# A change to a kernel

A Trainium2 kernel in raw Bass. Each change is traced through the code before it is run; then its result is given, and at the end why.

## The inputs

From the reference program:

~~~python
kernel_name = 'mk_macaron_d2_jaxref_r8_782ae7'
~~~

The reference program's inputs, by name, type and shape:

~~~text
L0_attn_hidden_states: float32 [1, 1024, 256]
L0_attn_Wq: float32 [256, 256]
L0_attn_Wk: float32 [256, 256]
L0_attn_Wv: float32 [256, 256]
L0_attn_Wo: float32 [256, 256]
L0_attn_learnable_bias: float32 [32, 128]
L0_attn_softmax_offset: float32 [32]
L0_ffn_gate_cp: float32 [2033]
L0_ffn_up_cp: float32 [2033]
L0_ffn_down_cp: float32 [2033]
L1_attn_w_q: float32 [256, 2048]
L1_attn_w_kv: float32 [256, 1024]
L1_attn_w_dense: float32 [2048, 256]
L1_ffn_w_gate_up: float32 [2048, 256]
L1_ffn_w_proj: float32 [256, 1024]
~~~

## The kernel

This version passes the check below. Parts that the changes do not touch are left out, as marked.

~~~python
from contextlib import ExitStack
import numpy as np
import concourse.bass as bass
from concourse import mybir
F32 = mybir.dt.float32
F32R = mybir.dt.float32r
BF16 = mybir.dt.bfloat16
F16 = mybir.dt.float16
U8 = mybir.dt.uint8
U32 = mybir.dt.uint32
ALU = mybir.AluOpType
ACT = mybir.ActivationFunctionType
AX_X = mybir.AxisListType.X
P = 128
S = 1024
D = 256
TB = S // P
KT = D // P
HALF = 512
INTER = 1024
MT = INTER // P
LN_EPS = 1e-5
RMS_EPS = float(np.finfo(np.float32).eps)
BIG = float(2.0 ** 100)
# ... lines 25 to 30 left out
ROWS = 96
# ... lines 32 to 38 left out
NW = INTER * D
NCHUNK = NW // P
SEG_ROWS = 32
def spline_grid():
# ... lines 43 to 46 left out
    in_next = i.reshape(NCHUNK, P) > first[:, None]
    assert (i.reshape(NCHUNK, P) - first[:, None]).max() == 1
    return first, f0, in_next
def round12(a):
    b = np.asarray(a, np.float32).view(np.uint32).astype(np.uint64)
    return ((b + 0x7FF + ((b >> 12) & 1)) & 0xFFFFF000).astype(np.uint32).view(np.float32)
def shape_constants():
# ... lines 54 to 56 left out
    g = np.zeros((2, 4, 4, NCHUNK))
# ... lines 58 to 63 left out
    gtab = np.tile(g.reshape(SEG_ROWS, NCHUNK), (3, 1)).astype(np.float32)
    u = np.arange(P) * ((NCTRL - 1.0) / (NW - 1.0))
    basis = np.zeros((2, SEG_ROWS, P), np.float32)
# ... lines 67 to 71 left out
    lo = round12(basis - hi)
    btab = np.concatenate([hi, hi, lo], axis=1).transpose(1, 0, 2).reshape(ROWS, 2 * P).copy()
    mask = in_next.T.astype(np.uint8)
    mask_in = mask.reshape(P, INTER, KT).transpose(0, 2, 1).reshape(P, NCHUNK)
    mask_dn = mask.reshape(P, D, MT).transpose(0, 2, 1).reshape(P, NCHUNK)
# ... lines 77 to 86 left out
    causal = np.where(np.arange(P)[:, None] >= np.arange(P)[None, :], 0.0, -BIG).astype(np.float32)
    mask_in, mask_dn = (np.ascontiguousarray(v).view(np.uint32) for v in (mask_in, mask_dn))
    return {"c_gtab": gtab, "c_btab": btab, "c_mask_in": mask_in, "c_mask_dn": mask_dn,
            "c_rope": rope, "c_ident": ident, "c_causal": causal}
def control_rows():
    first, _, _ = spline_grid()
    row = np.arange(SEG_ROWS)
# ... lines 94 to 97 left out
def build(nc, a):
    ctx = ExitStack()
    with ctx:
        def sem(name):
            return ctx.enter_context(nc.semaphore(name))
        class Zone:
            def __init__(self, at):
                self.at = at
            def __call__(self, name, shape, dt):
                n = 1
                for d in shape[1:]:
                    n *= d
                t = nc.alloc_sbuf_tensor_at(name, shape, dt, offset=self.at)
                self.at += -(-n * element_bytes(dt) // 32) * 32
                return t
        with ExitStack() as named:
            bank = [named.enter_context(nc.psum_tensor(f"bank{i}", [P, HALF], F32))[:, :] for i in range(8)]
        pair = [ctx.enter_context(nc.psum_tensor(f"pair{i}", [P, 2 * HALF], F32)) for i in range(2)]
        keep = Zone(16512)
        X = keep("X", [P, TB, D], F32)
        xn = keep("xn", [P, TB, D], F32)
        ln_zone = keep.at
        lnH = keep("lnH", [P, KT, S], F32R)
        lnL = keep("lnL", [P, KT, S], F32R)
# ... lines 122 to 133 left out
        zone_a = keep.at
        za = Zone(zone_a)
        W0 = za("W0", [P, 3, 2, KT * INTER], F32R)
        zone_z = za.at
        za = Zone(zone_a)
        WQ1 = za("WQ1", [P, 2, KT, H1 * DH], F32R)
        WKV1 = za("WKV1", [P, 2, KT, 2 * GR * DH], F32R)
        assert za.at <= zone_z
        z = Zone(zone_z)
        WGU1 = z("WGU1", [P, KT, 2 * INTER], F32R)
        WD1 = z("WD1", [P, MT, D], F32R)
        WO1 = z("WO1", [P, 2, H1, D], F32R)
        zone_f = z.at
        z = Zone(zone_f)
        NHR = 3
        sil = z("sil", [P, 2, HALF], F32)
        hf = z("hf", [P, 2, HALF], F32)
# ... lines 151 to 156 stand in the diff
        QN = 1024
        QC = QN // QG
        q_raw = z("q_raw", [P, 2, QN], F32)
        q_w = z("q_w", [P, 2, QN], BF16)
        q_abs = z("q_abs", [P, QN], BF16)
        q_hi = z("q_hi", [P, QN], BF16)
        q_lo = z("q_lo", [P, QN], BF16)
        q_keep = z("q_keep", [P, 6, QN], BF16)
        q_sum = z("q_sum", [P, QC], F32)
        q_s = z("q_s", [P, QC], BF16)
        q_t = z("q_t", [P, 2, QC], F32)
        assert z.at <= 229344, z.at
        z = Zone(zone_q)
        w_raw = z("w_raw", [P, 2, 2048], F32)
# ... lines 171 to 178 stand in the diff
        btabR = z("btabR", [ROWS, 2 * P], F32R)
        mask_in = z("mask_in", [P, NCHUNK // 4], U32)
# ... lines 181 to 187 stand in the diff
        V32 = z("V32", [P, 2, TB, GH, 32], F32)
        QX = z("QX", [P, TB, GH, ROWS], BF16)
        KX = z("KX", [P, TB, GH, ROWS], BF16)
        KT2 = z("KT2", [P, 2, GH, S], BF16)
        stripS = z("stripS", [P, 2, HALF], F32)
        stripT = z("stripT", [P, 2, GH, 2 * P], F32)
        M3 = z("M3", [P, TB, GH, 3], BF16)
        MT3 = z("MT3", [3 * GH, S], BF16)
        oS = z("oS", [P, S], F32)
# ... lines 197 to 202 left out
        WOA = z("WOA", [P, 2, KT, D], F32R)
        zone_pt = z.at
        PT = z("PT", [P, 2, GH, S], F32)
        assert z.at <= 229344, z.at
        z = Zone(zone_pt)
        rope = z("rope", [P, TB, 2, 2, D0], F32)
        WA = z("WA", [P, 2, KT, 3 * D], F32R)
        t1 = z("t1", [P, 2, 2, H0, D0], F32)
        t2 = z("t2", [P, 2, 2, H0, D0], F32)
        assert z.at <= 229344, z.at
        z = Zone(ln_zone)
        QT2 = z("QT2", [P, 2, GH, S], BF16)
        assert z.at <= ln_zone + 16384
        wa_raw = Zone(zone_z)("wa_raw", [P, KT, 4 * D], F32)
        z = Zone(zone_f)
        KH1 = z("KH1", [P, 2, GR, S], F16)
        VH1 = z("VH1", [P, 2, TB, GR * DH], F16)
        QH1 = z("QH1", [P, 2, 2, S], F16)
        P1 = z("P1", [P, 2, S], F32)
        PT1 = z("PT1", [P, 3, 2, S], F16)
        C1 = z("C1", [P, 2, DH], F32)
        CT1 = z("CT1", [P, 2, S], F32R)
        mx1 = z("mx1", [P, 2], F32)
        nm1 = z("nm1", [P, 2], F32)
        den1 = z("den1", [P, 2], F32)
# ... lines 228 to 238 stand in the diff
                     "w1_lo k_mm k_hi k_lo qp qp_hi qp_lo sc sc_mx sc_nm sc_exp tp tp_hi tp_lo pv1 rec_ c1 ct ct_hi ct_lo "
                     "dn dn_acc fin_tr out").split():
            s[name] = sem(name)
        w0_in = [sem(f"w0_in{i}") for i in range(3)]
        xh_in = [sem(f"xh_in{i}") for i in range(2)]
        strip_s = [sem(f"strip_s{i}") for i in range(2)]
        strip_t = [sem(f"strip_t{i}") for i in range(2)]
        quant_in = [sem(f"quant_in{i}") for i in range(2)]
        raw_in = [sem(f"raw_in{i}") for i in range(2)]
# ... lines 248 to 253 stand in the diff
            j0 = max(0, (ib + 1) * P - HALF)
            TILES1.append((ib, 0, j0, (ib + 1) * P - j0))
            for c, j in enumerate(range(0, j0, HALF)):
                TILES1.append((ib, c + 1, j, min(HALF, j0 - j)))
        N1 = len(TILES1)
        def look1_bank(i1):
            n = 5 if i1 < GH * N1 else 2
            return i1 % n, n
        def tiles2(jb):
# ... lines 263 to 272 left out
        def turn(g, slot):
            kind, d, h = TURNS.get(slot, (None, -NG, 0))
# ... lines 275 to 310 left out
        def quant_parts(t):
            n, steps = 2 * 6, 2 * MT - 1
# ... lines 313 to 325 left out
        for n in range(-1, STEPS + 1):
            if q_at(n) is not None:
# ... lines 328 to 340 left out
        block = ctx.enter_context(nc.Block())
        @block.sync
        def _(sp):
            xv = a["hidden"][0].rearrange("(t p) d -> p t d", p=P)
            sp.dma_start(ident, a["c_ident"]).then_inc(s["cst_in"], 16)
            sp.dma_start(causal[:, :], a["c_causal"]).then_inc(s["cst_in"], 16)
            for i in range(2):
                sp.dma_start(X[:, 4 * i:4 * i + 4, :], xv[:, 4 * i:4 * i + 4, :]).then_inc(xh_in[i], 16)
            sp.dma_start(btab[:, :], a["c_btab"]).then_inc(s["sp_gt"], 16)
# ... lines 350 to 363 stand in the diff
            off = a["off"]
            sp.dma_start(offb[:, :], bass.AP(off.tensor, off.offset, [[0, P], [1, H0]])).then_inc(s["off_in"], 16)
            def strip_first(v):
                if v >= 2:
                    sp.wait_ge(s["s1_max"], N1 * (v - 1))
                sp.dma_start(stripS[:, v % 2, HALF - 2 * P:HALF], a["band_rows"][v]).then_inc(strip_s[v % 2], 16)
            def strips_second(g):
                if g >= 2:
                    sp.wait_ge(s["s2_band"], NBAND * (g - 1))
                sp.dma_start(stripT[:, g % 2, :, :], a["band_cols"][GH * g:GH * (g + 1)].rearrange("h p c -> p h c")).then_inc(strip_t[g % 2], 16)
            def maxima_rows(g):
                sp.wait_ge(s["tq_ev"], count_tq(("m", g, 0)))
                if g == 0:
                    sp.wait_ge(s["pool_cst"], 11)
                if g >= 2:
                    sp.wait_ge(s["q_zero"], GH * (g - 1))
                for h in range(GH):
                    sp.dma_start(QT2[ROWS:ROWS + 3, g % 2, h, :], MT3[3 * h:3 * h + 3, :]).then_inc(s["m_in"], 16)
# ... lines 382 to 390 left out
            sp.wait_ge(s["x_new"], 2 * TB)
            for c in range(6):
                if c >= 2:
                    sp.wait_ge(s["q_round"], c - 1)
                if c < 4:
                    src = a["w_gu"][4 * P * c:4 * P * (c + 1), :].rearrange("(b p) d -> p b d", p=P)
                    sp.dma_start(q_raw[:, c % 2, :].rearrange("p (b d) -> p b d", b=4), src).then_inc(quant_in[c % 2], 16)
                else:
                    sp.dma_start(q_raw[:, c % 2, :], a["w_pj"][P * (c - 4):P * (c - 3), :]).then_inc(quant_in[c % 2], 16)
            sp.wait_ge(s["x_new"], 3 * TB)
            for c in range(5):
                if c >= 2:
                    sp.wait_ge(s["w1_lo"], c - 1)
# ... lines 404 to 410 left out
                sp.dma_start(dst, src).then_inc(raw_in[c % 2], 16)
            ov = a["out"][0].rearrange("(t p) d -> p t d", p=P)
            for tb in range(TB):
                sp.wait_ge(s["x_new"], 5 * TB + tb + 1)
                sp.dma_start(ov[:, tb, :], X[:, tb, :]).then_inc(s["out"], 16)
            sp.wait_ge(s["out"], 16 * TB)
        @block.gpsimd
        def _(pool):
            pool.memset(mhalf[:, :], -0.5).then_inc(s["pool_cst"], 1)
            pool.memset(ones[:, :], 1.0).then_inc(s["pool_cst"], 1)
            pool.wait_ge(s["pool_cst"], 2)
# ... lines 422 to 425 left out
            def squares(g):
                for t in range(2 * MT):
                    pool.wait_ge(s["sq"], 2 * MT * g + t + 1)
                    cols = sqa[:, HALF * (t // MT):HALF * (t // MT + 1)]
                    if t % MT == 0:
                        pool.tensor_scalar(cols, sq[:, t % 2, :], 1.0, 0.0, ALU.mult, ALU.add).then_inc(s["sqa"], 1)
                    else:
                        pool.wait_ge(s["sqa"], 2 * MT * g + t)
                        pool.tensor_tensor(cols, cols, sq[:, t % 2, :], ALU.add).then_inc(s["sqa"], 1)
# ... lines 435 to 440 stand in the diff
            pool.memset(MX[:, :, :, :, :], LOWEST).then_inc(s["pool_cst"], 1)
            pool.memset(stripS[:, :, 0:HALF - 2 * P], 0.0).then_inc(s["pool_cst"], 1)
            pool.memset(QX[:, :, :, :], 0.0).then_inc(s["pool_cst"], 1)
            pool.memset(KX[:, :, :, :], 0.0).then_inc(s["pool_cst"], 1)
            pool.wait_ge(s["pool_cst"], 7)
            pool.memset(KT2[ROWS:P, :, :, :], 1.0).then_inc(s["pool_cst"], 1)
            pool.wait_ge(s["v_mm"], TB)
            pool.memset(QT2[ROWS:P, :, :, :], 0.0).then_inc(s["pool_cst"], 1)
            pool.wait_ge(s["pool_cst"], 9)
            for par in range(2):
                pool.memset(V32[:, par, :, :, D0:D0 + 1], 1.0).then_inc(s["pool_cst"], 1)
            pool.wait_ge(s["v9"], TB)
            pool.wait_ge(s["pool_cst"], 11)
            for g in range(NG):
                if g >= 2:
                    pool.wait_ge(s["vst"], g)
                    for h in range(GH):
# ... lines 458 to 460 left out
                        pool.memset(QT2[ROWS:P, g % 2, h, :], 0.0).then_inc(s["q_zero"], 1)
                    pool.wait_ge(s["q_zero"], GH * (g - 1))
                    pool.wait_ge(s["pv"], TB * (g - 1))
                pool.tensor_scalar(V32[:, g % 2, :, :, 0:D0], V9[:, :, GH * g:GH * (g + 1), :], 1.0, 0.0, ALU.mult, ALU.add).then_inc(s["vst"], 1)
            norm(2)
            norm(3)
            squares(0)
            norm(4)
            norm(5)
            squares(1)
        @block.scalar
# ... lines 472 to 488 stand in the diff
                    copy(lnH[:, b % 2, HALF * (b // 2):HALF * (b // 2 + 1)], bank[b]).then_inc(s["ln_hi"], 1)
            def ffn(f, side=None):
                base, g = 2 * MT * f, f - 2
                def finish(tc):
                    act.wait_ge(s["down"], base + MT * (tc + 1))
                    for hh in range(2):
                        copy(OT[:, hh, HALF * tc:HALF * (tc + 1)], bank[2 * tc + hh]).then_inc(s["ot"], 1)
                for t in range(2 * MT + 1):
                    if t < 2 * MT:
                        act.wait_ge(s["gate"], base + t + 1)
# ... lines 499 to 504 stand in the diff
                        if base + u >= NHR:
                            act.wait_ge(s["down"], base + u - NHR + 1)
                        copy(hH[:, (base + u) % NHR, :], hf[:, u % 2, :]).then_inc(s["hhi"], 1)
                        if g >= 0:
# ... lines 509 to 514 stand in the diff
                        side(t)
                finish(1)
            def attention_weights():
                act.wait_ge(s["x_new"], TB)
                act.wait_ge(s["wa_in"], 16)
                copy(WA[:, 0, :, :], wa_raw[:, :, 0:3 * D]).then_inc(s["wa_hi"], 1)
                copy(WOA[:, 0, :, :], wa_raw[:, :, 3 * D:4 * D]).then_inc(s["wa_hi"], 1)
            def qkv():
                for tb in range(TB):
                    act.wait_ge(s["v_mm"], tb + 1)
                    copy(V9[:, tb, :, :].rearrange("p h d -> p (h d)"), bank[2 + tb % 2][:, 0:D]).then_inc(s["v9"], 1)
                    act.wait_ge(s["rt2"], tb + 1)
                    copy(QKP[:, tb, :, :, 0:D0], t1[:, tb % 2, :, :, :]).then_inc(s["p_hi"], 1)
                    act.wait_ge(s["p_r1"], tb + 1)
                    copy(QKP[:, tb, :, :, D0:2 * D0], t2[:, tb % 2, :, :, :]).then_inc(s["p_mid"], 1)
            tqb = bank[5].bitcast(BF16)
            def empty_tq(use):
                kind, g, h = use
                act.wait_ge(s["tq"], count_tq(use))
                if kind == "m":
                    if g:
                        act.wait_ge(s["m_in"], 16 * GH * g)
                    copy(MT3[:, :], tqb[0:3 * GH, :]).then_inc(s["tq_ev"], 1)
                else:
                    copy((KT2 if kind == "k" else QT2)[0:ROWS, g % 2, h, :], tqb[0:ROWS, :]).then_inc(s["tq_ev"], 1)
# ... lines 540 to 572 left out
            def outputs(g):
# ... lines 574 to 576 left out
                for b in range(2):
                    copy(oS[:, HALF * b:HALF * (b + 1)], bank[6 + b]).then_inc(s["acc_ev"], 1)
            def round_chunk(c):
# ... lines 580 to 582 left out
                copy(q_w[:, c % 2, :], q_raw[:, c % 2, :]).then_inc(s["q_round"], 1)
# ... lines 584 to 587 left out
            def quant_out(c):
                act.wait_ge(s["q_tr"], c + 1)
                src = bank[4 + c % 2].bitcast(BF16)
                if c < 4:
                    copy(WGU1[:, :, 4 * P * c:4 * P * (c + 1)], src.rearrange("p (k n) -> p k n", k=2)).then_inc(s["q_ev"], 1)
                else:
                    copy(WD1[:, :, P * (c - 4):P * (c - 3)], src.rearrange("p (k n) -> p k n", k=8)).then_inc(s["q_ev"], 1)
            def grouped():
                for t in range(16):
                    act.wait_ge(s["k_mm"], t + 1)
                    dst = KH1[:, 0, t // 2, HALF * (t % 2):HALF * (t % 2 + 1)] if t < 8 else VH1[:, 0, t - 8, :]
                    copy(dst, bank[t % 4]).then_inc(s["k_hi"], 1)
# ... lines 600 to 607 left out
                for n in range(-1, STEPS + 6):
                    if n >= 6 and (n - 6) % 4 == 3:
# ... lines 610 to 613 left out
                        copy(CT1[:, 0, HALF * (q % 2):HALF * (q % 2 + 1)], bank[7]).then_inc(s["ct_hi"], 1)
                    if 2 <= n <= STEPS + 1:
                        m = n - 2
                        for c in range(1 if block_of(m) < 4 else 2):
# ... lines 618 to 622 left out
                            copy(PT1[:, m % 3, 0, HALF * c:HALF * c + P * nb], bank[4 + at_rt[use] % 2][:, 0:P * nb]).then_inc(s["tp_hi"], 1)
# ... lines 624 to 626 left out
                    if h is not None:
                        for c in range(2):
                            act.wait_ge(s["qp"], 2 * h + c + 1)
                            copy(QH1[:, h % 2, 0, HALF * c:HALF * (c + 1)], bank[4 + at_rt[("q", h, c)] % 2]).then_inc(s["qp_hi"], 1)
            transposed(0)
            splines()
# ... lines 633 to 645 left out
            grouped()
            transposed(6)
            ffn(3)
        @block.tensor
        def _(pe):
            def products(out, lhs, rhs, passes, last_kt=KT, first=True, last=True):
                todo = [(k, l, r) for k in range(last_kt) for l, r in passes]
                for i, (k, l, r) in enumerate(todo):
                    ins = pe.matmul(out, lhs(l, k), rhs(r, k), start=first and i == 0, stop=last and i == len(todo) - 1)
# ... lines 655 to 674 stand in the diff
                    for hh in range(2):
                        for b in range(4):
                            ins = pe.transpose(bank[2 * th + hh][:, P * b:P * (b + 1)], xn[:, 4 * th + b, P * hh:P * (hh + 1)], ident)
                        ins.then_inc(s["ln_tr"], 1)
            def norm(n):
                i = TR_OF_SUB[n]
                transposed(i, s["ln_xn"], (TB * n + 4, TB * n + 8))
            def ffn(f):
                n = SUB_OF_FFN[f]
                base, g = 2 * MT * f, f - 2
# ... lines 685 to 690 stand in the diff
                        if f < 2:
                            def lhs(p, k):
                                return W0[:, m, p, INTER * k + P * mt_:INTER * k + P * (mt_ + 1)]
                        else:
                            def lhs(p, k):
                                return WGU1[:, k, INTER * m + P * mt_:INTER * m + P * (mt_ + 1)]
                        products(bank[b + t % 2], lhs, lambda p, k: ln(p, k, HALF * tc, HALF), passes).then_inc(s[name], 1)
# ... lines 698 to 703 stand in the diff
                            w = W0[:, 2, l, D * k + P * hh:D * k + P * (hh + 1)] if f < 2 else WD1[:, k, P * hh:P * (hh + 1)]
                            ins = pe.matmul(bank[2 * tc + hh], w, (hH if p == 0 else hL)[:, r, :],
                                            start=(k == 0 and i == 0), stop=(k == MT - 1 and i == len(passes) - 1))
                    ins.then_inc(s["down"], 1)
                def back(tc):
                    pe.wait_ge(s["ot"], 4 * f + 2 * tc + 2)
                    for b in range(2):
                        for q in range(2):
                            for hh in range(2):
                                tb = 2 * b + q
                                ins = pe.transpose(bank[2 * tc + b][:, D * q + P * hh:D * q + P * (hh + 1)],
# ... lines 715 to 725 stand in the diff
                        back(0)
                if g >= 0:
                    pe.wait_ge(s["sqa"], 2 * MT * (g + 1))
                    pe.wait_ge(s["silu"], base + 2 * MT)
                    for tb in range(TB):
                        ins = pe.matmul(bank[4][:, tb:tb + 1], sqa[:, P * tb:P * (tb + 1)], ones[:, 0:1], start=True, stop=True)
                    ins.then_inc(s["rs"], 1)
                back(1)
            def qkv():
# ... lines 735 to 744 left out
            def stack(use):
                kind, g, h = use
                wait_tq_bank(pe, use)
                for tb in range(TB):
                    src = {"k": KX[:, tb, h, :], "q": QX[:, tb, h, :], "m": M3[:, tb, :, :].rearrange("p h q -> p (h q)")}[kind]
                    ins = pe.transpose(tqb[0:3 * GH if kind == "m" else ROWS, P * tb:P * (tb + 1)], src, identb[:, :])
                ins.then_inc(s["tq"], 1)
            def look1(g, h, k):
                ib, _, j0, nj = TILES1[k]
                i1 = N1 * (GH * g + h) + k
                if k == 0:
                    pe.wait_ge(s["tq_ev"], count_tq(("q", g, h)))
                    if g == 0 and h == 0:
                        pe.wait_ge(s["pool_cst"], 11)
                    if g >= 2:
                        pe.wait_ge(s["q_zero"], GH * (g - 2) + h + 1)
                to, n = look1_bank(i1)
                if i1 >= n:
                    pe.wait_ge(s["s1_max"], i1 - n + 1)
                pe.matmul(bank[to][:, 0:nj], QT2[:, g % 2, h, P * ib:P * (ib + 1)], KT2[:, g % 2, h, j0:j0 + nj],
# ... lines 765 to 861 left out
            def grouped():
# ... lines 863 to 881 left out
                def scores(n):
                    h, ib = n // TB, block_of(n)
                    to = pair[n % 2]
# ... lines 885 to 888 left out
                    for c in range(1 if ib < 4 else 2):
                        nj = min(HALF, P * (ib + 1) - HALF * c)
                        out = to[:, HALF * c:HALF * c + nj]
# ... lines 892 to 894 left out
                    ins = pe.matmul(to[:, P * ib:P * (ib + 1)], identb[:, :], causalb[:, :], start=False, stop=True, skip_group_check=True)
# ... lines 896 to 903 left out
                for n in range(-1, STEPS + 6):
# ... lines 905 to 908 left out
                    if n >= 0 and q_at(n) is not None:
# ... lines 910 to 941 left out
                for b in range(4):
                    for q in range(2):
                        for hh in range(2):
                            tb = 2 * b + q
                            ins = pe.transpose(bank[b][:, D * q + P * hh:D * q + P * (hh + 1)], ACC1[:, hh, P * ORDER.index(tb):P * (ORDER.index(tb) + 1)], ident)
                    ins.then_inc(s["fin_tr"], 1)
            pe.wait_ge(s["cst_in"], 32)
            norm(0)
            splines()
# ... lines 951 to 959 left out
            pe.wait_ge(s["q_ev"], 6)
            ffn(2)
            norm(4)
            grouped()
            norm(5)
            ffn(3)
        @block.vector
        def _(dve):
            def constants():
# ... lines 969 to 1006 stand in the diff
                        dve.wait_ge(xh_in[h], 16)
                    else:
                        dve.wait_ge(s["x_new"], TB * n)
                    for tb in range(4 * h, 4 * h + 4):
                        dve.bn_stats(stats[:, tb, :], X[:, tb, :]).then_inc(s["ln_stats"], 1)
                    for tb in range(4 * h, 4 * h + 4):
                        dve.wait_ge(s["ln_stats"], TB * n + tb + 1)
                        dve.bn_aggr(mv[:, tb, :], stats[:, tb, :]).then_inc(s["ln_aggr"], 1)
                    dve.wait_ge(s["ln_aggr"], TB * n + 4 * h + 4)
                    dve.tensor_scalar(veps[:, 4 * h:4 * h + 4], mv[:, 4 * h:4 * h + 4, 1], LN_EPS, None, ALU.add).then_inc(s["ln_veps"], 1)
                for h in range(2):
# ... lines 1018 to 1023 stand in the diff
                    dve.wait_ge(s["ln_hi"], 4 * i + b + 1)
                    cols = slice(HALF * (b // 2), HALF * (b // 2 + 1))
                    dve.tensor_tensor(lnL[:, b % 2, cols], bank[b], lnH[:, b % 2, cols].bitcast(F32), ALU.subtract).then_inc(s["ln_lo"], 1)
            def ffn(f, side=None):
                n = SUB_OF_FFN[f]
                base, g = 2 * MT * f, f - 2
                def add_back(tb):
                    out = bank[tb // 2][:, D * (tb % 2):D * (tb % 2 + 1)]
                    dve.scalar_tensor_tensor(out=X[:, tb, :], in0=out, scalar=0.5 if g < 0 else rms_r[:, tb:tb + 1], in1=X[:, tb, :],
                                             op0=ALU.mult, op1=ALU.add).then_inc(s["x_new"], 1)
                for t in range(2 * MT + 1):
                    if t < 2 * MT:
                        dve.wait_ge(s["silu"], base + t + 1)
                        dve.wait_ge(s["up"], base + t + 1)
                        if base + t >= 2:
                            dve.wait_ge(s["hhi"], base + t - 1)
                            dve.wait_ge(s["hlo"], base + t - 1)
# ... lines 1041 to 1050 stand in the diff
                            add_back(tb)
                    if side:
                        side(t)
                if g >= 0:
                    dve.wait_ge(s["rs"], g + 1)
                    dve.tensor_scalar(rms_v[:, :], bank[4][:, 0:TB], 4.0 / INTER, 4.0 * RMS_EPS, ALU.mult, ALU.add).then_inc(s["rms_v"], 1)
                    dve.wait_ge(s["rms_r"], g + 1)
                for tb in range(4 if g < 0 else 0, TB):
                    dve.wait_ge(s["yt"], 4 * f + tb // 2 + 1)
                    add_back(tb)
            def attention_weights():
                for i, (dst, lo, n) in enumerate(((WA, 0, 3 * D), (WOA, 3 * D, D))):
                    dve.wait_ge(s["wa_hi"], i + 1)
                    dve.tensor_tensor(dst[:, 1, :, :], wa_raw[:, :, lo:lo + n], dst[:, 0, :, :].bitcast(F32), ALU.subtract).then_inc(s["wa_lo"], 1)
            def qkv():
                dve.wait_ge(s["off_in"], 32)
                hd = D0 // 2
                def low(tb):
                    dve.wait_ge(s["p_mid"], tb + 1)
                    dve.tensor_tensor(QKP[:, tb, :, :, 2 * D0:3 * D0], t2[:, tb % 2, :, :, :], QKP[:, tb, :, :, D0:2 * D0], ALU.subtract).then_inc(s["p_lo"], 1)
                for tb in range(TB):
# ... lines 1072 to 1079 left out
                    dve.tensor_tensor(t1[:, tb % 2, :, :, :], qk, cos, ALU.mult).then_inc(s["rt1"], 1)
                    for half in range(2):
                        to, fr = slice(hd * half, hd * (half + 1)), slice(hd * (1 - half), hd * (2 - half))
                        dve.tensor_tensor(t2[:, tb % 2, :, :, to], qk[:, :, :, fr], sin[:, :, :, to], ALU.mult).then_inc(s["rt1"], 1)
# ... lines 1084 to 1088 left out
                    dve.tensor_tensor(t2[:, tb % 2, :, :, :], t1[:, tb % 2, :, :, :], QKP[:, tb, :, :, 0:D0], ALU.subtract).then_inc(s["p_r1"], 1)
                low(TB - 1)
                dve.wait_ge(s["p_lo"], TB)
                dve.wait_ge(s["pool_cst"], 11)
            def expand(g):
                heads = slice(GH * g, GH * (g + 1))
# ... lines 1095 to 1105 left out
            def band(g, jb, h):
# ... lines 1107 to 1109 left out
                for c, (b, i0, ni) in enumerate(tiles):
                    n, at = band_of(i0, ni, jb)
                    if n > 0:
# ... lines 1113 to 1115 left out
                        dve.tensor_tensor(out, out, stripT[:, g % 2, h, at:at + n], ALU.add).then_inc(s["s2_band"], 1)
# ... lines 1117 to 1130 left out
            def maxima(g):
# ... lines 1132 to 1140 left out
                dve.tensor_scalar(mt[0][:, :, :], mt[1][:, :, :], -1.0, None, ALU.mult).then_inc(s["m_ops"], 1)
# ... lines 1142 to 1148 left out
                dve.tensor_tensor(mt[2][:, :, :], mt[0][:, :, :], M3[:, :, :, 0], ALU.subtract).then_inc(s["m_ops"], 1)
# ... lines 1150 to 1152 left out
                dve.tensor_tensor(M3[:, :, :, 2], mt[2][:, :, :], M3[:, :, :, 1], ALU.subtract).then_inc(s["m_ops"], 1)
            def outputs(g, w):
# ... lines 1155 to 1157 left out
                tok = slice(4 * w, 4 * (w + 1))
# ... lines 1159 to 1164 left out
                dve.tensor_tensor(dst, o[:, :, :, 0:D0], REC[:, tok, :].unsqueeze(3).broadcast_to([P, 4, GH, D0]), ALU.mult).then_inc(s["on"], 1)
# ... lines 1166 to 1197 left out
            def quantise(c, part):
# ... lines 1199 to 1205 left out
                def round_weights():
                    dve.wait_ge(s["q_ops"], b + 3)
                    dve.wait_ge(s["q_th2"], c + 1)
                    dve.tensor_tensor(q_hi[:, :], q_hi[:, :], q_lo[:, :], ALU.subtract).then_inc(s["q_ops"], 1)
                    dve.wait_ge(s["q_ops"], b + 4)
                    dve.tensor_tensor(hi3(q_lo), hi3(q_hi), wide(q_s[:, :]), ALU.mult).then_inc(s["q_ops"], 1)
                    dve.wait_ge(s["q_ops"], b + 5)
                    dve.tensor_tensor(q_hi[:, :], q_lo[:, :], w, ALU.subtract).then_inc(s["q_ops"], 1)
# ... lines 1214 to 1220 left out
                dve.tensor_scalar(q_s[:, :], q_sum[:, :], 1.0 / QG, QMIN, ALU.mult, ALU.max).then_inc(s["q_ops"], 1)
                dve.wait_ge(s["q_ops"], b + 2)
                for i, sg in enumerate((1.0, -1.0)):
                    dve.tensor_scalar(q_t[:, i, :], q_s[:, :], sg * 257.0 / 512.0, None, ALU.mult).then_inc(s["q_th"], 1)
# ... lines 1225 to 1227 left out
            def layer1_weights(c):
                dve.wait_ge(raw_in[c % 2], 16 * (c // 2 + 1))
                if c < 2:
                    hi, lo = (WQ1[:, p, c, :] for p in range(2))
                elif c == 2:
                    hi, lo = (WKV1[:, p, :, :].rearrange("p k n -> p (k n)") for p in range(2))
                else:
                    hi, lo = (WO1[:, p, 8 * (c - 3):8 * (c - 2), :].rearrange("p e n -> p (e n)") for p in range(2))
                dve.tensor_copy(hi, w_raw[:, c % 2, :]).then_inc(s["w1_hi"], 1)
                dve.wait_ge(s["w1_hi"], c + 1)
                dve.tensor_tensor(lo, w_raw[:, c % 2, :], hi.bitcast(F32), ALU.subtract).then_inc(s["w1_lo"], 1)
            def grouped():
                for t in range(16):
                    dve.wait_ge(s["k_hi"], t + 1)
                    hi, lo = (KH1[:, p, t // 2, HALF * (t % 2):HALF * (t % 2 + 1)] if t < 8 else VH1[:, p, t - 8, :] for p in range(2))
                    dve.tensor_tensor(lo, bank[t % 4], hi, ALU.subtract).then_inc(s["k_lo"], 1)
                def scores(n):
# ... lines 1245 to 1252 left out
                    dve.tensor_scalar(nm1[:, n % 2:n % 2 + 1], mx1[:, n % 2:n % 2 + 1], -SCALE1, None, ALU.mult).then_inc(s["sc_nm"], 1)
# ... lines 1254 to 1264 left out
                for n in range(-1, STEPS + 6):
                    if 0 <= n < STEPS:
                        scores(n)
                    if 2 <= n <= STEPS + 1:
# ... lines 1269 to 1273 left out
                        for c in range(1 if block_of(m) < 4 else 2):
# ... lines 1275 to 1277 left out
                            cols = slice(HALF * c, HALF * c + P * nb)
                            dve.tensor_tensor(PT1[:, m % 3, 1, cols], bank[4 + at_rt[use] % 2][:, 0:P * nb], PT1[:, m % 3, 0, cols], ALU.subtract).then_inc(s["tp_lo"], 1)
                    h = q_at(n)
                    if h is not None:
                        for c in range(2):
                            dve.wait_ge(s["qp_hi"], 2 * h + c + 1)
                            cols = slice(HALF * c, HALF * (c + 1))
                            dve.tensor_tensor(QH1[:, h % 2, 1, cols], bank[4 + at_rt[("q", h, c)] % 2], QH1[:, h % 2, 0, cols], ALU.subtract).then_inc(s["qp_lo"], 1)
                    if n >= 6 and (n - 6) % 4 == 3:
                        q = (n - 6) // 4
                        dve.wait_ge(s["ct_hi"], q + 1)
                        cols = slice(HALF * (q % 2), HALF * (q % 2 + 1))
                        dve.tensor_tensor(CT1[:, 1, cols], bank[7], CT1[:, 0, cols].bitcast(F32), ALU.subtract).then_inc(s["ct_lo"], 1)
                    if n >= TB and n % TB == DENSE_AT and n < STEPS:
                        accumulate(n // TB - 1)
                    if 4 <= n <= STEPS + 3:
                        m = n - 4
                        dve.wait_ge(s["rec_"], m + 1)
                        dve.wait_ge(s["pv1"], m + 1)
                        if m >= 2:
                            dve.wait_ge(s["ct"], m - 1)
                        dve.tensor_scalar(C1[:, m % 2, :], bank[6][:, 0:DH], rec1[:, m % 4:m % 4 + 1], None, ALU.mult).then_inc(s["c1"], 1)
                accumulate(H1 - 1)
                for tb in range(TB):
# ... lines 1302 to 1309 stand in the diff
            qkv()
            attention()
            attention_out()
            norm(2)
            ffn(1, side=lambda t: [quantise(*cp) for cp in quant_parts(t)])
            norm(3)
            ffn(2, side=lambda t: layer1_weights(t // 3) if t % 3 == 2 and t < 15 else None)
            norm(4)
            grouped()
            norm(5)
            ffn(3)
def kernel(**inputs):
# ... lines 1322 to 1329 left out
    arrays = {
        "hidden": x["L0_attn_hidden_states"],
        "cp": np.stack([x[f"L0_ffn_{n}_cp"][rows] for n in ("gate", "up", "down")]),
# ... lines 1333 to 1348 left out
~~~

## The check

Each version is built for the chip and then run in the instruction-level simulator with its race detector on. The run must end, and the outputs must be finite and agree with the reference within bounds. A version can fail by a data race, a semaphore race, a deadlock, NaN or inf, wrong values, a read of memory that it has not written, or a refusal by the build. The simulator fills memory that was never written with NaN and refuses most reads of bytes that still belong to an earlier tile.

## Change 1, to the kernel above

~~~diff
--- before.py
+++ after.py
@@ -151,6 +151,7 @@
         hH = z("hH", [P, NHR, HALF], F32R)
         hL = z("hL", [P, NHR, HALF], F32R)
         sq = z("sq", [P, 2, HALF], F32)
+        sqa_at = z.at
         sqa = z("sqa", [P, S], F32)
         OT = z("OT", [P, KT, S], F32)
         zone_q = z.at
@@ -171,8 +172,8 @@
         assert z.at <= 229344, z.at
         z = Zone(zone_z)
         gtab = z("gtab", [ROWS, NCHUNK], F32)
-        cprow = z("cprow", [ROWS, 2, NCHUNK], F32)
-        gcR = z("gcR", [ROWS, 2, NCHUNK], F32R)
+        cprow = z("cprow", [ROWS, 3, NCHUNK], F32)
+        gcR = z("gcR", [ROWS, 3, NCHUNK], F32R)
         assert z.at <= zone_f
         z = Zone(zone_q)
         btab = z("btab", [ROWS, 2 * P], F32)
@@ -181,7 +182,6 @@
         mask_dn = z("mask_dn", [P, NCHUNK // 4], U32)
         wf = z("wf", [P, 2, HALF], F32)
         assert z.at <= 229344
-        gc = Zone(z.at)("gc", [ROWS, NCHUNK], F32)
         z = Zone(zone_z)
         QKP = z("QKP", [P, TB, 2, H0, 24], BF16)
         V9 = z("V9", [P, TB, H0, D0], F32)
@@ -228,11 +228,9 @@
         rec1 = z("rec1", [P, 4], F32)
         assert z.at <= 229344, z.at
         ACC1 = xn[:, :, :].rearrange("p t d -> p (t d)").rearrange("p (k s) -> p k s", k=KT)
-        z = Zone(zone_z + 48 * 1024)
-        causal = z("causal", [P, P], F32)
-        assert z.at <= zone_f
+        causal = Zone(sqa_at)("causal", [P, P], F32)
         s = {}
-        for name in ("cst_in cst pool_cst off_in sp_gc sp_gt sp_mask sp_a sp_b sp_wf sp_pred sp_hi sp_lo ln_stats ln_aggr "
+        for name in ("cst_in cst pool_cst off_in sp_mask_dn sp_gc sp_gp sp_gh sp_gl sp_gt sp_mask sp_a sp_b sp_wf sp_pred sp_hi sp_lo ln_stats ln_aggr "
                      "ln_veps ln_rstd ln_xn ln_tr ln_hi ln_lo x_new gate up silu h hhi hlo down ot yt sq sqa rs rms_v "
                      "rms_r wa_in wa_hi wa_lo qk_mm v_mm rt1 rt2 p_hi p_r1 p_mid p_lo v9 qx vst tq tq_ev s1 s1_max m_ops "
                      "eo s2 s2_band m_in q_zero s2_exp pv acc_ev otr on wo_mm den q_th q_th2 q_round q_abs_ q_ops q_tr q_ev w1_hi "
@@ -248,6 +246,21 @@
         TR_OF_SUB = [0, 1, 3, 4, 5, 6]
         SUB_OF_FFN = [0, 2, 3, 5]
         PASSES3 = ((0, 0), (0, 1), (1, 0))
+        CHUNKS = [(0, 0), (0, 2), (1, 0), (1, 2), (0, 1), (0, 3), (1, 1), (2, 0), (1, 3), (2, 1), (2, 2), (2, 3)]
+        PIECES = [(0, slice(0, NCHUNK // 2)), (1, slice(0, NCHUNK // 2)), (0, slice(NCHUNK // 2, NCHUNK)), (1, slice(NCHUNK // 2, NCHUNK)),
+                  (2, slice(0, NCHUNK))]
+        AHEAD = 4
+        CHUNKS_AT = {0: [4, 5], 1: [6, 7], 2: [8], 3: [9], 4: [10], 5: [11]}
+        def chunks_in(f, t):
+            return CHUNKS_AT.get(t, []) if f == 0 else []
+        def chunk_banks(j):
+            if j < AHEAD:
+                return 4 + j % 2, 6 + j % 2
+            return (0, 1) if j in (5, 7) else (2, 3)
+        def chunk_before(j):
+            return {4: None, 5: None, 6: 4, 7: 5, 8: 6, 9: 8, 10: 9, 11: 10}[j] if j >= AHEAD else (j - 2 if j >= 2 else None)
+        def count_chunks(pieces):
+            return max(CHUNKS.index(p) for p in pieces) + 1
         PASSES2 = ((0, 0), (0, 1))
         TILES1 = []
         for ib in range(TB):
@@ -350,14 +363,12 @@
             for r in range(3):
                 sp.dma_start(gtab[SEG_ROWS * r:SEG_ROWS * (r + 1), :], a["c_gtab"][SEG_ROWS * r:SEG_ROWS * (r + 1), :]).then_inc(s["sp_gt"], 16)
             for m in range(3):
-                if m == 2:
-                    sp.wait_ge(s["sp_gc"], 3)
                 for r in range(3):
-                    sp.dma_start(cprow[SEG_ROWS * r:SEG_ROWS * (r + 1), m % 2, :], a["cp"][m]).then_inc(w0_in[m], 16)
-                if m == 0:
+                    sp.dma_start(cprow[SEG_ROWS * r:SEG_ROWS * (r + 1), m, :], a["cp"][m]).then_inc(w0_in[m], 16)
+                if m == 1:
                     sp.dma_start(mask_in[:, :], a["c_mask_in"]).then_inc(s["sp_mask"], 16)
-                    sp.dma_start(mask_dn[:, :], a["c_mask_dn"]).then_inc(s["sp_mask"], 16)
-            sp.wait_ge(s["sp_gc"], 9)
+            sp.dma_start(mask_dn[:, :], a["c_mask_dn"]).then_inc(s["sp_mask_dn"], 16)
+            sp.wait_ge(s["sp_lo"], 12)
             sp.dma_start(wa_raw[:, :, :], a["wqkvo"].rearrange("(k p) n -> p k n", p=P)).then_inc(s["wa_in"], 16)
             sp.wait_ge(s["x_new"], TB)
             sp.dma_start(rope[:, :, :, :, :].rearrange("p t w q d -> p (t w q d)"), a["c_rope"]).then_inc(s["off_in"], 16)
@@ -435,6 +446,11 @@
                 pool.wait_ge(s["rms_v"], g + 1)
                 pool.tensor_tensor(rms_r[:, :], rms_v[:, :], mhalf[:, :], ALU.pow).then_inc(s["rms_r"], 1)
             norm(0)
+            pool.wait_ge(s["sp_gt"], 64)
+            for i in range(2, 5):
+                m, cols = PIECES[i]
+                pool.wait_ge(w0_in[m], 48)
+                pool.tensor_tensor(cprow[:, m, cols], gtab[:, cols], cprow[:, m, cols], ALU.mult).then_inc(s["sp_gp"], 1)
             norm(1)
             pool.wait_ge(s["x_new"], TB)
             pool.memset(V32[:, :, :, :, :], 0.0).then_inc(s["pool_cst"], 1)
@@ -472,17 +488,25 @@
         def _(act):
             def copy(out, in_):
                 return act.activation(out, in_, ACT.Copy)
+            def chunk_first(j):
+                act.wait_ge(s["sp_a"], j + 1)
+                if j >= 2:
+                    act.wait_ge(s["sp_lo"], j - 1)
+                copy(wf[:, j % 2, :], bank[chunk_banks(j)[0]]).then_inc(s["sp_wf"], 1)
+            def chunk_high(j):
+                m, c = CHUNKS[j]
+                act.wait_ge(s["sp_pred"], j + 1)
+                copy(W0[:, m, 0, HALF * c:HALF * (c + 1)], wf[:, j % 2, :]).then_inc(s["sp_hi"], 1)
             def splines():
-                for j in range(13):
-                    if j < 12:
-                        act.wait_ge(s["sp_a"], j + 1)
-                        if j >= 2:
-                            act.wait_ge(s["sp_lo"], j - 1)
-                        copy(wf[:, j % 2, :], bank[4 + j % 2]).then_inc(s["sp_wf"], 1)
+                for j in range(AHEAD + 1):
+                    if j < AHEAD:
+                        chunk_first(j)
                     if j >= 1:
-                        m, c = (j - 1) // 4, (j - 1) % 4
-                        act.wait_ge(s["sp_pred"], j)
-                        copy(W0[:, m, 0, HALF * c:HALF * (c + 1)], wf[:, (j - 1) % 2, :]).then_inc(s["sp_hi"], 1)
+                        chunk_high(j - 1)
+                for i in range(2, 5):
+                    m, cols = PIECES[i]
+                    act.wait_ge(s["sp_gp"], i - 1)
+                    copy(gcR[:, m, cols], cprow[:, m, cols]).then_inc(s["sp_gh"], 1)
             def transposed(i):
                 for b in range(4):
                     act.wait_ge(s["ln_tr"], 4 * i + b + 1)
@@ -499,6 +523,8 @@
                         if base + t >= 2:
                             act.wait_ge(s["h"], base + t - 1)
                         act.activation(sil[:, t % 2, :], bank[4 + t % 2], ACT.Silu).then_inc(s["silu"], 1)
+                    for j in chunks_in(f, t):
+                        chunk_first(j)
                     if t >= 1:
                         u = t - 1
                         act.wait_ge(s["h"], base + u + 1)
@@ -509,6 +535,8 @@
                             if 2 * MT * g + u >= 2:
                                 act.wait_ge(s["sqa"], 2 * MT * g + u - 1)
                             act.activation(sq[:, u % 2, :], hf[:, u % 2, :], ACT.Square).then_inc(s["sq"], 1)
+                    for j in chunks_in(f, t):
+                        chunk_high(j)
                     if t == MT + 2:
                         finish(0)
                     if side:
@@ -655,20 +683,22 @@
                 return ins
             def ln(part, k, lo, n):
                 return (lnH if part == 0 else lnL)[:, k, lo:lo + n]
+            def chunk(j):
+                m, c = CHUNKS[j]
+                pe.wait_ge(s["sp_gl"], 5 if m == 2 else m + 1 if j < AHEAD else m + 3)
+                view = gcR[:, m, :].rearrange("p (i k) -> p k i", k=KT if m < 2 else MT)
+                rhs = view[:, c // 2, HALF * (c % 2):HALF * (c % 2 + 1)] if m < 2 else view[:, 2 * c:2 * c + 2, :]
+                to, last = chunk_banks(j), chunk_before(j)
+                if last is not None:
+                    pe.wait_ge(s["sp_wf"], last + 1)
+                pe.matmul(bank[to[0]], btabR[:, 0:P], rhs, start=True, stop=True).then_inc(s["sp_a"], 1)
+                if last is not None:
+                    pe.wait_ge(s["sp_pred"], last + 1)
+                pe.matmul(bank[to[1]], btabR[:, P:2 * P], rhs, start=True, stop=True).then_inc(s["sp_b"], 1)
             def splines():
-                pe.wait_ge(s["cst"], 3)
-                for j in range(12):
-                    m, c = j // 4, j % 4
-                    if c == 0:
-                        pe.wait_ge(s["sp_gc"], 3 * (m + 1))
-                    view = gcR[:, m % 2, :].rearrange("p (i k) -> p k i", k=KT if m < 2 else MT)
-                    rhs = view[:, c // 2, HALF * (c % 2):HALF * (c % 2 + 1)] if m < 2 else view[:, 2 * c:2 * c + 2, :]
-                    if j >= 2:
-                        pe.wait_ge(s["sp_wf"], j - 1)
-                    pe.matmul(bank[4 + j % 2], btabR[:, 0:P], rhs, start=True, stop=True).then_inc(s["sp_a"], 1)
-                    if j >= 2:
-                        pe.wait_ge(s["sp_pred"], j - 1)
-                    pe.matmul(bank[6 + j % 2], btabR[:, P:2 * P], rhs, start=True, stop=True).then_inc(s["sp_b"], 1)
+                pe.wait_ge(s["cst"], 1)
+                for j in range(AHEAD):
+                    chunk(j)
             def transposed(i, ready, per_half):
                 for th in range(2):
                     pe.wait_ge(ready, per_half[th])
@@ -685,6 +715,8 @@
                 passes = PASSES3 if f < 2 else PASSES2
                 def gate_up(t):
                     tc, mt_ = t // MT, t % MT
+                    if f == 0 and t in (0, 4):
+                        pe.wait_ge(s["sp_lo"], count_chunks([(0, t // 4), (0, t // 4 + 2), (1, t // 4), (1, t // 4 + 2)]))
                     for m, (b, name, freed) in enumerate(((4, "gate", "silu"), (6, "up", "h"))):
                         if base + t >= 2:
                             pe.wait_ge(s[freed], base + t - 1)
@@ -698,6 +730,8 @@
                 def down(t):
                     tc, k = t // MT, t % MT
                     pe.wait_ge(s["hlo"], base + t + 1)
+                    if f == 0 and t < MT and t % 2 == 0:
+                        pe.wait_ge(s["sp_lo"], count_chunks([(2, t // 2)]))
                     r = (base + t) % NHR
                     for hh in range(2):
                         for i, (l, p) in enumerate(passes):
@@ -715,11 +749,11 @@
                                                    OT[:, hh, HALF * tc + P * tb:HALF * tc + P * (tb + 1)], ident)
                         ins.then_inc(s["yt"], 1)
                 pe.wait_ge(s["ln_lo"], 4 * TR_OF_SUB[n] + 4)
-                if f == 0:
-                    pe.wait_ge(s["sp_lo"], 12)
                 for t in range(2 * MT + 2):
                     if t < 2 * MT:
                         gate_up(t)
+                    for j in chunks_in(f, t):
+                        chunk(j)
                     if t >= 2:
                         down(t - 2)
                     if t == MT + 4:
@@ -969,38 +1003,44 @@
                 dve.wait_ge(s["cst_in"], 32)
                 dve.tensor_copy(identb[:, :], ident).then_inc(s["cst"], 1)
                 dve.tensor_copy(causalb[:, :], causal[:, :]).then_inc(s["cst"], 1)
-            def splines():
+            def spline_tables():
                 dve.wait_ge(s["sp_gt"], 64)
                 dve.tensor_copy(btabR[:, :], btab[:, :]).then_inc(s["cst"], 1)
-                def coefficients(m):
+                for i in range(2):
+                    coefficients(i)
+            def splines():
+                for j in range(AHEAD + 1):
+                    if j < AHEAD:
+                        chunk_select(j)
+                    if j >= 1:
+                        chunk_low(j - 1)
+            def coefficients(i):
+                m, cols = PIECES[i]
+                if i < 2:
                     dve.wait_ge(w0_in[m], 48)
-                    if m:
-                        dve.wait_ge(s["sp_gc"], 3 * m)
-                    dve.tensor_tensor(gc[:, :], gtab[:, :], cprow[:, m % 2, :], ALU.mult).then_inc(s["sp_gc"], 1)
-                    dve.wait_ge(s["sp_gc"], 3 * m + 1)
-                    if m == 2:
-                        dve.wait_ge(s["sp_b"], 4)
-                    dve.tensor_copy(gcR[:, m % 2, :], gc[:, :]).then_inc(s["sp_gc"], 1)
-                    dve.wait_ge(s["sp_gc"], 3 * m + 2)
-                    lo = gcR[SEG_ROWS:2 * SEG_ROWS, m % 2, :]
-                    dve.tensor_tensor(lo, gc[SEG_ROWS:2 * SEG_ROWS, :], lo.bitcast(F32), ALU.subtract).then_inc(s["sp_gc"], 1)
-                coefficients(0)
-                coefficients(1)
-                dve.wait_ge(s["sp_mask"], 32)
-                for j in range(13):
-                    if j == 5:
-                        coefficients(2)
-                    if j < 12:
-                        m, c = j // 4, j % 4
-                        dve.wait_ge(s["sp_wf"], j + 1)
-                        dve.wait_ge(s["sp_b"], j + 1)
-                        mask = (mask_in if m < 2 else mask_dn)[:, :].bitcast(U8)[:, HALF * c:HALF * (c + 1)]
-                        dve.copy_predicated(wf[:, j % 2, :], mask, bank[6 + j % 2]).then_inc(s["sp_pred"], 1)
-                    if j >= 1:
-                        m, c = (j - 1) // 4, (j - 1) % 4
-                        dve.wait_ge(s["sp_hi"], j)
-                        cols = slice(HALF * c, HALF * (c + 1))
-                        dve.tensor_tensor(W0[:, m, 1, cols], wf[:, (j - 1) % 2, :], W0[:, m, 0, cols].bitcast(F32), ALU.subtract).then_inc(s["sp_lo"], 1)
+                    dve.tensor_tensor(cprow[:, m, cols], gtab[:, cols], cprow[:, m, cols], ALU.mult).then_inc(s["sp_gc"], 1)
+                    dve.wait_ge(s["sp_gc"], 2 * i + 1)
+                    dve.tensor_copy(gcR[:, m, cols], cprow[:, m, cols]).then_inc(s["sp_gc"], 1)
+                    dve.wait_ge(s["sp_gc"], 2 * i + 2)
+                else:
+                    dve.wait_ge(s["sp_gh"], i - 1)
+                lo = gcR[SEG_ROWS:2 * SEG_ROWS, m, cols]
+                dve.tensor_tensor(lo, cprow[SEG_ROWS:2 * SEG_ROWS, m, cols], lo.bitcast(F32), ALU.subtract).then_inc(s["sp_gl"], 1)
+            def chunk_select(j):
+                m, c = CHUNKS[j]
+                if j == 0:
+                    dve.wait_ge(s["sp_mask"], 16)
+                if (m, c) == (2, 0):
+                    dve.wait_ge(s["sp_mask_dn"], 16)
+                dve.wait_ge(s["sp_wf"], j + 1)
+                dve.wait_ge(s["sp_b"], j + 1)
+                mask = (mask_in if m < 2 else mask_dn)[:, :].bitcast(U8)[:, HALF * c:HALF * (c + 1)]
+                dve.copy_predicated(wf[:, j % 2, :], mask, bank[chunk_banks(j)[1]]).then_inc(s["sp_pred"], 1)
+            def chunk_low(j):
+                m, c = CHUNKS[j]
+                dve.wait_ge(s["sp_hi"], j + 1)
+                cols = slice(HALF * c, HALF * (c + 1))
+                dve.tensor_tensor(W0[:, m, 1, cols], wf[:, j % 2, :], W0[:, m, 0, cols].bitcast(F32), ALU.subtract).then_inc(s["sp_lo"], 1)
             def norm(n):
                 for h in range(2):
                     if n == 0:
@@ -1018,6 +1058,8 @@
                     dve.wait_ge(s["ln_rstd"], 2 * n + h + 1)
                     for tb in range(4 * h, 4 * h + 4):
                         dve.tensor_scalar(xn[:, tb, :], X[:, tb, :], mv[:, tb, 0:1], rstd[:, tb:tb + 1], ALU.subtract, ALU.mult).then_inc(s["ln_xn"], 1)
+                if n == 0:
+                    spline_tables()
                 transposed(TR_OF_SUB[n])
             def transposed(i):
                 for b in range(4):
@@ -1041,10 +1083,14 @@
                         if g >= 0 and 2 * MT * g + t >= 2:
                             dve.wait_ge(s["sq"], 2 * MT * g + t - 1)
                         dve.tensor_tensor(hf[:, t % 2, :], sil[:, t % 2, :], bank[6 + t % 2], ALU.mult).then_inc(s["h"], 1)
+                    for j in chunks_in(f, t):
+                        chunk_select(j)
                     if t >= 1:
                         u = base + t - 1
                         dve.wait_ge(s["hhi"], u + 1)
                         dve.tensor_tensor(hL[:, u % NHR, :], hf[:, u % 2, :], hH[:, u % NHR, :].bitcast(F32), ALU.subtract).then_inc(s["hlo"], 1)
+                    for j in chunks_in(f, t):
+                        chunk_low(j)
                     if t == MT + 5 and g < 0:
                         for tb in range(4):
                             dve.wait_ge(s["yt"], 4 * f + tb // 2 + 1)
@@ -1302,8 +1348,10 @@
                     dve.wait_ge(s["fin_tr"], tb // 2 + 1)
                     dve.tensor_tensor(X[:, tb, :], bank[tb // 2][:, D * (tb % 2):D * (tb % 2 + 1)], X[:, tb, :], ALU.add).then_inc(s["x_new"], 1)
             norm(0)
+            splines()
+            for i in range(2, 5):
+                coefficients(i)
             constants()
-            splines()
             ffn(0)
             norm(1)
             attention_weights()
~~~

### Trace

1. Hunks in order.
- `sqa_at = z.at` records the byte where `sqa` starts.
- `cprow` and `gcR` grow from 2 slots to 3.
- `gc` is removed.
- `causal` moves from `zone_z + 48K` to `sqa_at`.
- New semaphores are `sp_mask_dn`, `sp_gp`, `sp_gh` and `sp_gl`.
- Tables `CHUNKS`, `PIECES`, `CHUNKS_AT`, `chunk_banks` and `chunk_before` are added.
- SP drops its wait before m=2, splits the mask semaphores, and gates `wa_raw` on `sp_lo` 12.
- Pool multiplies pieces 2 to 4.
- ACT splits its chunk work and copies pieces 2 to 4 into `gcR`.
- PE runs 4 chunks early and 8 inside `ffn(0)`, with `cst` 1 instead of 3 and staged `sp_lo` waits.
- DVE splits the tables and chunks the same way and moves `constants()` after `splines()`.

2. Space. NCHUNK = 1024*256/128 = 2048. `gtab` is 8192 B, `cprow` 3*8192 = 24576 and `gcR` 24576, in all 57344. The span zone_z to zone_f holds WGU1 (2*2048*4 = 16384), WD1 (8*256*4 = 8192) and WO1. The slices `8*(c-3):8*(c-2)` for c=3,4 give H1=16, so WO1 is 2*16*256*4 = 32768. That sums to 57344, and `assert z.at <= zone_f` holds with equality.

3. Is `causal` overwritten before its read? It is 512 B inside `sqa`. In `ffn(0)` the active buffers are sil, hf, hH, hL and OT; `sqa` is written only by `squares`, for f>=2. `cprow` and `gcR` end at zone_f, and zone_q starts after OT. Pool's memsets of attention buffers wait `x_new` >= TB, and DVE makes those increments after `causalb`. DVE is a strict FIFO, so the read comes first.

4. Piece against chunk. For m<2 the view is `(i k)` with k=2, and chunk c takes i from 512*(c%2), hence columns 1024*(c%2) to 1024*(c%2)+1023. Chunks 0 to 3 are (0,0), (0,2), (1,0), (1,2), all in the first half, which is pieces 0 and 1. PE waits `sp_gl` 1 for m=0 and 2 for m=1. Chunks 4, 5 (m=0, odd c) wait 3, chunks 6, 8 (m=1) wait 4, and m=2 waits 5. DVE increments `sp_gl` in order i=0..4, so each value names its own piece. ACT writing the second half of `gcR` beside PE's reads touches disjoint columns.

5. Coefficient chain. For i<2 DVE multiplies in place in `cprow` over an identical pattern, waits `sp_gc` 2i+1, copies, waits 2i+2 and subtracts. For i=2: Pool waits `sp_gt` 64 (btab plus three gtab DMAs) and `w0_in[0]` 48; ACT waits `sp_gp` 1; DVE waits `sp_gh` 1. For i=4 the last two are 3 and 3. Pool's operands are all SBUF, and the subtract's two inputs both start at partition 32. Nothing is read unwritten: the lo rows come from the hi copy just completed.

6. Could `wa_raw` (2*1024*4 = 8192 B at zone_z) land on a live `gtab`? It covers exactly `gtab`. `sp_lo` 12 follows chunk 11, which needed `sp_gl` 5, after Pool's last multiply. Closed.

7. Early chunks. j=0..3 use banks 4/6, 5/7, 4/6, 5/7; j=2 waits `sp_wf` 1 and `sp_pred` 1. PE's `cst` 1 can be met only by the `btabR` copy, since `spline_tables()` in `norm(0)` precedes `constants()` on DVE. The first `gate_up` waits `sp_lo` 4, so banks 4 to 7 are free for it.

8. Interleaved banks. Chunks 4, 6, 8, 9, 10, 11 use 2/3; 5 and 7 use 0/1. Predecessors: 6 after 4, 7 after 5, 8 after 6, 9 after 8, 10 after 9, 11 after 10. These match bank reuse, and both sides are waited (`sp_wf`, `sp_pred`). Chunks 4 and 5 have no predecessor, but the normalisation's use of banks 0 to 3 ends with `ln_lo` 4, waited before the loop. `down(0)` writes banks 0,1 after `sp_lo` 8, which includes chunk 7. `down(8)` writes 2,3 after the `sp_lo` 12 waited by `down(6)`.

9. Deadlock at t=0: PE runs gate_up(0), chunks 4 and 5. ACT does silu(0), first(4) with `sp_lo` 3, first(5) with `sp_lo` 4, then high(4), high(5). DVE does h(0), select 4 and 5, then low 4 and 5 on `sp_hi` 5, 6. ACT's highs need `sp_pred` 5, 6, posted before DVE waits for them. It advances.

10. t=1: PE chunk 6 needs `sp_wf` 5 and `sp_pred` 5; chunk 7 needs 6 and 6, all from t=0. ACT first(6), first(7) need `sp_lo` 5, 6, also from t=0. ACT then posts `hhi` 1. DVE selects 6 and 7, and its hL waits `hhi` 1, posted without needing DVE's lows of this trip. No cycle.

11. t=2: PE chunk 8 needs chunk 6's reads, and `down(0)` needs `sp_lo` 8 from DVE's t=1. t=4: gate_up waits max index 8, plus one, = 9; low(8) is issued at t=2. `down(2)` waits 10, low(9) at t=3. t=6: `down(4)` waits 11, low(10) at t=4. t=8: `down(6)` waits 12, low(11) at t=5. Every producing trip is earlier than the consuming one.

12. Do those waits cover the weights used? gate_up with mt 0..3 reads c=0 and c=2; mt 4..7 reads c=1 and c=3, as the lists say. For the down weight, chunk c holds k=2c and 2c+1, and even t waits for `(2, t // 2)`. At tc=1 all are already present.

13. `wf` slot j%2: first(j) waits `sp_lo` j-1, so low(j-2) has read it. btabR, masks and wf lie past OT and survive `ffn(0)`. `rope` waits `x_new` TB.

14. Masks: j=0 waits `sp_mask` 16, one DMA; (2,0) at j=7 waits `sp_mask_dn` 16 and is the first m=2 chunk. With a slot per m, the removed `sp_gc` 3 wait guarded nothing that remains.

15. Does PE now read `identb` or `causalb` unordered? The `cst` 3 wait is gone. The first use is in attention stacks, whose inputs come from DVE work after `constants()`. The waits in `wait_tq_bank` are left out. Still, PE's next sublayer `norm(1)` waits `ln_xn` at 12 and 16, increments by DVE instructions issued after both copies. The Trainium skill's PSUM page gives VectorE's queue as strict FIFO, and engine-attached increments fire on completion, so those counts place the copies earlier. PE reads identb only after that.

16. Weighing. No bank, slot or count is found open, and no waiting cycle appears. The riskiest new access is PE's read of `identb` and `causalb` without a direct wait, closed by `transposed(i, s["ln_xn"], (TB * n + 4, TB * n + 8))`. Next is chunk 7 in banks 0/1 before `down(0)`, closed by the `sp_lo` 8 wait. The forecast is that the version passes.

Verdict before the run: it passes the check (chance of passing: 86 in 100).

### Result

The version passed the check. It also gave the right result on a Trainium2 chip.

## Why change 1 passed

A near version failed with a semaphore race:

~~~text
SemaphoreRace: DVE (I-13067) waits for semaphore $109 sp_mask >= 16, which can be met by SP (I-152) (incremented it to 16) and also by SP (I-156) (incremented it to 32): on hardware the wait may pass after either.
~~~

From that version to this one:

~~~diff
--- before.py
+++ after.py
@@ -231,5 +231,5 @@
         causal = Zone(sqa_at)("causal", [P, P], F32)
         s = {}
-        for name in ("cst_in cst pool_cst off_in sp_gc sp_gp sp_gh sp_gl sp_gt sp_mask sp_a sp_b sp_wf sp_pred sp_hi sp_lo ln_stats ln_aggr "
+        for name in ("cst_in cst pool_cst off_in sp_mask_dn sp_gc sp_gp sp_gh sp_gl sp_gt sp_mask sp_a sp_b sp_wf sp_pred sp_hi sp_lo ln_stats ln_aggr "
                      "ln_veps ln_rstd ln_xn ln_tr ln_hi ln_lo x_new gate up silu h hhi hlo down ot yt sq sqa rs rms_v "
                      "rms_r wa_in wa_hi wa_lo qk_mm v_mm rt1 rt2 p_hi p_r1 p_mid p_lo v9 qx vst tq tq_ev s1 s1_max m_ops "
@@ -368,5 +368,5 @@
                 if m == 1:
                     sp.dma_start(mask_in[:, :], a["c_mask_in"]).then_inc(s["sp_mask"], 16)
-            sp.dma_start(mask_dn[:, :], a["c_mask_dn"]).then_inc(s["sp_mask"], 16)
+            sp.dma_start(mask_dn[:, :], a["c_mask_dn"]).then_inc(s["sp_mask_dn"], 16)
             sp.wait_ge(s["sp_lo"], 12)
             sp.dma_start(wa_raw[:, :, :], a["wqkvo"].rearrange("(k p) n -> p k n", p=P)).then_inc(s["wa_in"], 16)
@@ -1029,6 +1029,8 @@
             def chunk_select(j):
                 m, c = CHUNKS[j]
-                if j in (0, CHUNKS.index((2, 0))):
-                    dve.wait_ge(s["sp_mask"], 16 if j == 0 else 32)
+                if j == 0:
+                    dve.wait_ge(s["sp_mask"], 16)
+                if (m, c) == (2, 0):
+                    dve.wait_ge(s["sp_mask_dn"], 16)
                 dve.wait_ge(s["sp_wf"], j + 1)
                 dve.wait_ge(s["sp_b"], j + 1)
~~~

The version holds because each mask DMA now has a counter that only it raises. `mask_in` goes to `s["sp_mask"]` and `mask_dn` to `s["sp_mask_dn"]`. `chunk_select` waits `sp_mask` 16 at j=0 and `sp_mask_dn` 16 at chunk (2, 0), which is j=7.

In the near version both DMAs raised `sp_mask`, and j=0 waited for 16 of a possible 32. Its message says that this wait can be met by SP (I-152), which raised it to 16, and also by SP (I-156), which raised it to 32. These are the `mask_in` and `mask_dn` transfers, the only printed lines of the near version that raise `sp_mask`, by 16 each and in that order. The deciding rule is behind the message: an increment that a wait does not count must be ordered after that wait or after the increments it counts, and the `mask_dn` increment was ordered after neither.

The DMA page gives the chip's side. Each transfer's 16 arrives in parts, nothing orders the data writes of two DMAs in flight, and two of them sharing a semaphore can fill the count early. `copy_predicated` could then read `mask_in` before it has all landed; no run shows that harm.

Before the change both masks also shared `sp_mask`, but `dve.wait_ge(s["sp_mask"], 32)` waited for the full total, which only both completions can give.

The rest of the schedule holds by per-piece counts on `sp_gl`, bank predecessors in `chunk_before`, and staged `sp_lo` waits of 4, 8, 9, 10, 11 and 12.

The trace in hindsight. Step 14 decided it: "j=0 waits `sp_mask` 16, one DMA", with a separate counter for the mask first needed at j=7. It is brief and gives no reason why a shared counter would fail; step 16 ranks other places as riskier. The recount agrees: 57344 bytes in step 2, `sp_gl` 1 to 5 in step 4, and the trips and `sp_lo` values of steps 9 to 11. Step 15 rests partly on left-out lines, such as the tensor engine's calls after `splines()`. The passing run settles in the simulator its doubt about `identb` and `causalb`, and the waiting cycles examined in steps 9 to 11.

To carry over. When a wait for the total of several DMAs on one semaphore is split into earlier partial waits, check that each increment a partial wait does not count is ordered after that wait or after the increments it counts. Two unordered transfers that are waited for separately need a semaphore each.
